# GNN kernel, first and second phases: prefetch of the kept node groups, order of the early group work, a ScalarE warm-up, and the place of the weight split

A Trainium2 kernel in raw Bass, reviewed for correctness before it was run.

## The reference

~~~python
import numpy as np
import jax
import jax.numpy as jnp
def _softmax(x, axis=-1):
    return jax.nn.softmax(x, axis=axis)
def _gelu(x):
    return jax.nn.gelu(x, approximate=True)
def _silu(x):
    return jax.nn.silu(x)
def _sigmoid(x):
    return jax.nn.sigmoid(x)
def _layernorm(x, axis=-1, eps=1e-05):
    m = jnp.mean(x, axis=axis, keepdims=True)
    v = jnp.var(x, axis=axis, keepdims=True)
    return (x - m) / jnp.sqrt(v + eps)
def _scatter_add(tgt, idx, src, axis=0):
    return tgt.at[idx].add(src)
def _segment_sum(src, seg, n):
    return jax.ops.segment_sum(src, seg, n)
kernel_name = 'mk_gnn_preln_d2_gnn_r64_19785d'
def setup_inputs(seed: int=0):
    np.random.seed(seed)
    _w = jnp.asarray
    def _rec_inputs():
        import jax
        import jax.numpy as jnp
        _gk = jax.random.key(seed)
        x = -0.0002117 + 1 * jax.random.normal(jax.random.fold_in(_gk, 1), (50000, 256), jnp.float32)
        src = jax.random.randint(jax.random.fold_in(_gk, 2), (12500,), 0, 50000, jnp.int32)
        dst = jnp.minimum((50000 * jax.random.uniform(jax.random.fold_in(_gk, 3), (12500,)) ** 2.0).astype(jnp.int32), 49999)
        _o = jnp.argsort(dst, stable=True)
        src = src[_o]
        dst = dst[_o]
        edge_attr_256 = -5.16925e-05 + 1.00005 * jax.random.normal(jax.random.fold_in(_gk, 13), (12500, 256), jnp.float32)
        return (x, src, dst, edge_attr_256)
    x, src, dst, edge_attr_256 = _rec_inputs()
    def _L0_gnn_setup():
        import jax, jax.numpy as jnp
        import numpy as np
        N_NODES = 100000
        N_EDGES = 6250
        C = 256
        NUM_GRAPHS = 64
        EPS = 1e-05
        key = jax.random.key(seed)
        ks = jax.random.split(key, 12)
        x = jax.random.normal(ks[0], (N_NODES, C), dtype=jnp.float32)
        edge_index = jax.random.randint(ks[1], (2, N_EDGES), 0, N_NODES, dtype=jnp.int32)
        edge_attr = jax.random.normal(ks[2], (N_EDGES, C), dtype=jnp.float32)
        batch = jnp.sort(jax.random.randint(ks[3], (N_NODES,), 0, NUM_GRAPHS, dtype=jnp.int32))
        s1 = 1.0 / np.sqrt(C)
        s2 = 1.0 / np.sqrt(2 * C)
        W1 = jax.random.normal(ks[4], (C, 2 * C), dtype=jnp.float32) * s1
        b1 = jnp.zeros((2 * C,), dtype=jnp.float32)
        bn_gamma = jnp.ones((2 * C,), dtype=jnp.float32)
        bn_beta = jnp.zeros((2 * C,), dtype=jnp.float32)
        W2 = jax.random.normal(ks[5], (2 * C, C), dtype=jnp.float32) * s2
        b2 = jnp.zeros((C,), dtype=jnp.float32)
        ln_w = jnp.ones((C,), dtype=jnp.float32)
        ln_b = jnp.zeros((C,), dtype=jnp.float32)
        gn_w = jnp.ones((C,), dtype=jnp.float32)
        gn_b = jnp.zeros((C,), dtype=jnp.float32)
        gn_ms = jnp.ones((C,), dtype=jnp.float32)
        return dict(x=x, edge_index=edge_index, edge_attr=edge_attr, batch=batch, W1=W1, b1=b1, bn_gamma=bn_gamma, bn_beta=bn_beta, W2=W2, b2=b2, ln_w=ln_w, ln_b=ln_b, gn_w=gn_w, gn_b=gn_b, gn_ms=gn_ms)
    _L0_gnn_all = _L0_gnn_setup()
    _L0_gnn_in = {k: v for k, v in _L0_gnn_all.items() if k in ('W1', 'b1', 'bn_gamma', 'bn_beta', 'W2', 'b2', 'ln_w', 'ln_b', 'gn_w', 'gn_b', 'gn_ms')}
    del _L0_gnn_all
    def _L1_gnn_setup():
        import jax, jax.numpy as jnp
        import numpy as np
        N_NODES = 10000
        N_EDGES = 5000
        D = 256
        key = jax.random.key(seed)
        k_x, k_w, k_m, k_s, k_d = jax.random.split(key, 5)
        x = jax.random.normal(k_x, (N_NODES, D), dtype=jnp.float32)
        W = jax.random.normal(k_w, (D, D), dtype=jnp.float32)
        M = jax.random.normal(k_m, (D, D), dtype=jnp.float32)
        edge_src = jax.random.randint(k_s, (N_EDGES,), 0, N_NODES, dtype=jnp.int64)
        edge_dst = jax.random.randint(k_d, (N_EDGES,), 0, N_NODES, dtype=jnp.int64)
        return {'x': x, 'W': W, 'M': M, 'edge_src': edge_src, 'edge_dst': edge_dst}
    _L1_gnn_all = _L1_gnn_setup()
    _L1_gnn_in = {k: v for k, v in _L1_gnn_all.items() if k in ('W', 'M')}
    del _L1_gnn_all
    return {'x': x, 'src': src, 'dst': dst, 'edge_attr_256': edge_attr_256, 'L0_gnn_W1': _L0_gnn_in['W1'], 'L0_gnn_b1': _L0_gnn_in['b1'], 'L0_gnn_bn_gamma': _L0_gnn_in['bn_gamma'], 'L0_gnn_bn_beta': _L0_gnn_in['bn_beta'], 'L0_gnn_W2': _L0_gnn_in['W2'], 'L0_gnn_b2': _L0_gnn_in['b2'], 'L0_gnn_ln_w': _L0_gnn_in['ln_w'], 'L0_gnn_ln_b': _L0_gnn_in['ln_b'], 'L0_gnn_gn_w': _L0_gnn_in['gn_w'], 'L0_gnn_gn_b': _L0_gnn_in['gn_b'], 'L0_gnn_gn_ms': _L0_gnn_in['gn_ms'], 'L1_gnn_W': _L1_gnn_in['W'], 'L1_gnn_M': _L1_gnn_in['M']}
def reference(x, src, dst, edge_attr_256, L0_gnn_W1, L0_gnn_b1, L0_gnn_bn_gamma, L0_gnn_bn_beta, L0_gnn_W2, L0_gnn_b2, L0_gnn_ln_w, L0_gnn_ln_b, L0_gnn_gn_w, L0_gnn_gn_b, L0_gnn_gn_ms, L1_gnn_W, L1_gnn_M):
    import jax
    import jax.numpy as jnp
    def _L0_gnn_ref(x, edge_index, edge_attr, batch, W1, b1, bn_gamma, bn_beta, W2, b2, ln_w, ln_b, gn_w, gn_b, gn_ms):
        import jax, jax.numpy as jnp
        import numpy as np
        N_NODES = 100000
        N_EDGES = 6250
        C = 256
        NUM_GRAPHS = 64
        EPS = 1e-05
        src, dst = (edge_index[0], edge_index[1])
        msg = jax.nn.relu(x[src] + edge_attr)
        agg = jnp.zeros_like(x).at[dst].add(msg)
        h = x + agg
        h = h @ W1 + b1
        mu = jnp.mean(h, axis=0)
        var = jnp.mean((h - mu) ** 2, axis=0)
        h = (h - mu) / jnp.sqrt(var + EPS) * bn_gamma + bn_beta
        h = jax.nn.relu(h) @ W2 + b2
        cnt = jax.ops.segment_sum(jnp.ones((h.shape[0],), h.dtype), batch, NUM_GRAPHS)
        denom = jnp.maximum(cnt, 1.0) * C
        mean_g = jax.ops.segment_sum(h.sum(axis=1), batch, NUM_GRAPHS) / denom
        h = h - mean_g[batch][:, None]
        var_g = jax.ops.segment_sum((h * h).sum(axis=1), batch, NUM_GRAPHS) / denom
        h = h * jax.lax.rsqrt(var_g + EPS)[batch][:, None] * ln_w + ln_b
        cnt_c = jnp.maximum(cnt, 1.0)[:, None]
        mean = jax.ops.segment_sum(h, batch, NUM_GRAPHS) / cnt_c
        out = h - mean[batch] * gn_ms
        var2 = jax.ops.segment_sum(out * out, batch, NUM_GRAPHS) / cnt_c
        out = out * jax.lax.rsqrt(var2 + EPS)[batch] * gn_w + gn_b
        out = jax.nn.relu(out)
        return x + out
    def _L1_gnn_ref(x, W, M, edge_src, edge_dst):
        import jax, jax.numpy as jnp
        import numpy as np
        N_NODES = 10000
        N_EDGES = 5000
        D = 256
        self_term = x @ W
        msg = x @ M
        agg = jax.ops.segment_sum(msg[edge_src], edge_dst, num_segments=x.shape[0])
        return jax.nn.relu(self_term + agg)
    edge_index = jnp.stack([src, dst])
    batch0 = jnp.zeros((50000,), jnp.int32)
    h = jnp.maximum(_layernorm(x, axis=-1), 0.0)
    x = x + _L0_gnn_ref(h, edge_index, edge_attr_256, batch0, L0_gnn_W1, L0_gnn_b1, L0_gnn_bn_gamma, L0_gnn_bn_beta, L0_gnn_W2, L0_gnn_b2, L0_gnn_ln_w, L0_gnn_ln_b, L0_gnn_gn_w, L0_gnn_gn_b, L0_gnn_gn_ms)
    h = jnp.maximum(_layernorm(x, axis=-1), 0.0)
    x = x + _L1_gnn_ref(h, L1_gnn_W, L1_gnn_M, src, dst)
    return x
_drawn_inputs = setup_inputs
def setup_inputs(seed=0):
    import zlib
    import numpy as np
    out = dict(_drawn_inputs(seed))
    spreads = {'L0_gnn_b1': (0.0, 2.0),
     'L0_gnn_bn_gamma': (1.0, 0.2),
     'L0_gnn_bn_beta': (0.0, 0.276),
     'L0_gnn_b2': (0.0, 0.573),
     'L0_gnn_ln_w': (1.0, 0.6),
     'L0_gnn_ln_b': (0.0, 0.767),
     'L0_gnn_gn_w': (1.0, 0.2),
     'L0_gnn_gn_b': (0.0, 0.1),
     'L0_gnn_gn_ms': (1.0, 0.2)}
    factors = {}
    for name, (base, spread) in spreads.items():
        noise = np.random.default_rng([zlib.crc32(name.encode()), seed]).standard_normal(out[name].shape)
        drawn = base * np.exp(spread * noise) if base else spread * noise
        out[name] = jnp.asarray(drawn.astype(out[name].dtype))
    for name, factor in factors.items():
        out[name] = (out[name] * factor).astype(out[name].dtype)
    return out
~~~

## The kernel before

This version passed the check below.

Parts that the change does not touch are left out, as marked.

~~~python
import concourse.bass as bass
from concourse import mybir
from contextlib import ExitStack
import math
FP32 = mybir.dt.float32
FP32R = mybir.dt.float32r
I32 = mybir.dt.int32
ALU = mybir.AluOpType
ACT = mybir.ActivationFunctionType
NODES, CH, HID, EDGES = 50000, 256, 512, 12500
P = 128
T = 4
GC = P * T
WHOLE = NODES // GC
NG = WHOLE + 1
LAST = (NODES - WHOLE * GC) // T
COLS = NG * T
UW, RU = 24, 8
KC = CH // P
HC = HID // P
EP = P - 1
ET = -(-EDGES // EP)
EREST = EDGES - EP * (ET - 1)
ST = -(-EDGES // P)
SREST = EDGES - P * (ST - 1)
NO_ROW = 1 << 20
EPS = 1e-5
CA = CH + 16
SQ = 32
QUADS = P // SQ
# ... lines 31 to 33 left out
def ring(at, size):
    k, u, r, n = at
    assert n % size == 0
    return u % size, r * (n // size) + u // size
def is_int(k):
    return isinstance(k, int)
def inside(at, n):
# ... lines 41 to 46 left out
def columns(k):
    p, n = group_shape(k)
    return p * n
def group_rows(table, k):
    return table[bass.ds(k * GC, columns(k)), :].rearrange("(p t) c -> p t c", t=T)
def group_block(table, k):
    return table[k] if is_int(k) else table[bass.ds(k, 1)].rearrange("a p b n -> (a p) b n")
def xh_part(block):
    return block[:, 0, :].rearrange("p (t c) -> p t c", t=T)
def y_part(block):
# ... lines 57 to 69 left out
GU, EU = 6, 6
EH = EU // 2
AHEAD = 9
LAST_IDS = 10
def mixed_rounds(eng, group, edge, group_flush, edge_flush):
    def one_round(i):
        for u in range(GU):
# ... lines 77 to 93 left out
def gnn_kernel(nc, x, src, dst, edge_attr, W1, b1, bn_gamma, bn_beta, W2, b2, ln_w, ln_b,
               gn_w, gn_b, gn_ms, W, M, out):
    sum_table = nc.dram_tensor("sum_table", (ET * P, CH), FP32, kind="Internal").ap()
    id_table = nc.dram_tensor("id_table", (P * COLS, 1), I32, kind="Internal").ap()
    dst_table = nc.dram_tensor("dst_table", (ET * P,), I32, kind="Internal").ap()
    sorted_src = nc.dram_tensor("sorted_src", (ST * P, 1), I32, kind="Internal").ap()
    sorted_dst = nc.dram_tensor("sorted_dst", (ST * P, 1), I32, kind="Internal").ap()
    sorted_attr = nc.dram_tensor("sorted_attr", (ST * P, CH), FP32, kind="Internal").ap()
    xy_table = nc.dram_tensor("xy_table", (NG, P, 2, T * CH), FP32, kind="Internal").ap()
    x1_table = nc.dram_tensor("x1_table", (NODES, CH), FP32, kind="Internal").ap()
    x1d_table = nc.dram_tensor("x1d_table", (ET * P, CH), FP32, kind="Internal").ap()
    ht_table = nc.dram_tensor("ht_table", (2, QUADS, SQ, KC, QUADS, P), FP32, kind="Internal").ap()
    with ExitStack() as ctx:
        def sb(name, shape, dt=FP32, scope=ctx, side="left"):
            size = 4 * math.prod(shape[1:])
            return scope.enter_context(nc.sbuf_tensor(name, shape, dt, side=side, align_bytes=512 if size >= 512 else 64))
        weights = ctx.enter_context(ExitStack())
        phase = []
        def sem(name):
            phase.append(nc.alloc_semaphore(name))
# ... lines 114 to 118 left out
        bank = [ctx.enter_context(nc.psum_tensor(f"bank{i}", [P, 512], FP32)) for i in range(2)]
        pair = [ctx.enter_context(nc.psum_tensor(f"pair{i}", [P, 2, 512], FP32)) for i in range(3)]
# ... lines 121 to 130 left out
        WM = sb("WM", [P, 2, KC, CH])
# ... lines 132 to 155 left out
        SC = 8
        CW = ST * P // SC
# ... lines 158 to 222 left out
        G, B = bank[0], (bank[1], pair[2][:, 1, :])
        tot_ps = pair[0][:, 0, 0:CH]
        GH = 3
# ... lines 226 to 290 left out
        N = float(NODES)
        bn_ready = sem("bn_ready")
        sums_made = sem("sums_made")
        NU = 4
        AU = 2
        KEPT = 2 * NU
        MOST = NG - 7
# ... lines 298 to 333 left out
        HIGH_BY_ACT = (0, 2)
# ... lines 335 to 342 left out
        with ExitStack() as scope, nc.Block() as block:
# ... lines 344 to 350 left out
            WT = r32[:].rearrange("p a b -> p (a b)")[:, 2 * CH:2 * CH + KC * HID].rearrange(
# ... lines 352 to 356 left out
            def xbuf(k):
                return xh_part(xy_kept[:, k, :, :]) if stays(k) else xr2[:, k % NU, :, :]
            def ybuf(k):
                return y_part(xy_kept[:, k, :, :]) if stays(k) else yr[:, k % AU, :, :]
            def turned_part(k, c, n):
                if by_tensor(k):
# ... lines 363 to 367 left out
            def _(sp):
                def group(at):
                    if not inside(at, NG):
                        return
# ... lines 372 to 374 left out
                    after(sp, h_done, k - GU + 1)
                    sp.dma_start(xr[0:p, s, 0:n, :], group_rows(x, k)).then_inc(x_in[s], 16)
                def edge(at):
                    if inside(at, ET):
                        t = at[0]
                        s, _ = ring(at, EU)
                        after(sp, msg_done, t - EU + 1)
                        n = EREST if is_int(t) and t == ET - 1 else EP
                        lead = 0 if is_int(t) and t == 0 else 1
                        here = bass.ds(t * EP - lead, n + lead)
                        sp.dma_start(e_ea[1 - lead:1 + n, s, :], edge_attr[here, :],
                                     cond=unsorted_sp < 1).then_inc(ea_in[s], 16)
                        sp.dma_start(e_ea[1 - lead:1 + n, s, :], sorted_attr[here, :],
                                     cond=unsorted_sp > 0).then_inc(ea_in[s], 16)
                        sp.dma_start(e_bc[:, s, :], dst_columns(t)).then_inc(ea_in[s], 16)
                    at = back(at, 8)
                    if inside(at, ET):
                        t = at[0]
                        s, _ = ring(at, EU)
                        sp.wait_ge(tot_kept, t + 1)
                        sp.dma_start(sum_table[bass.ds(t * P, P), :], e_tot[:, s, 0:CH]).then_inc(sum_out[s], 16)
                sp.wait_ge(pads, 1)
                full = EP * (ET - 1)
                for tile, table, shift in ((dst_rows, dst, 0), (src_rows, src, 0)):
                    sp.dma_start(tile[0:ET - 1, 1:P],
                                 table[shift:shift + full].rearrange("(t p) -> t p", p=EP)).then_inc(idx_loaded, 16)
                    sp.dma_start(tile[ET - 1:ET, 1:1 + EREST - shift],
                                 table[full + shift:EDGES].rearrange("(a p) -> a p", a=1)).then_inc(idx_loaded, 16)
                group((0, 0, 0, GU))
                sp.wait_ge(no_rows_made, 1)
                sp.dma_start(id_table.rearrange("(p t) a -> p (t a)", t=COLS), no_rows[:]).then_inc(ids_clear, 16)
                for k in range(1, 4):
                    group((k, k, 0, GU))
                sp.wait_ge(flag_made, 1)
                unsorted_sp = sp.value_load(unsorted[0:1, 0:1], min_val=0, max_val=1)
# ... lines 410 to 412 left out
                                               (next_rows, sorted_dst, 1)):
                        sp.dma_start(tile[0:ET - 1, 1:P], table[shift:shift + full, :].rearrange(
                            "(t p) a -> t (p a)", p=EP)).then_inc(rows_again, 16)
                        sp.dma_start(tile[ET - 1:ET, 1:1 + EREST - shift], table[full + shift:EDGES, :].rearrange(
                            "(a p) b -> a (p b)", a=1)).then_inc(rows_again, 16)
                    sp.wait_ge(rows_again, 96)
                sp.wait_ge(rows_float, 1)
                sp.dma_start(dst_table.rearrange("(t p) -> t p", p=P), dst_rows[:]).then_inc(dst_out, 16)
                for k in range(4, GU):
                    group((k, k, 0, GU))
                sp.dma_start(W1s[:], W1.rearrange("(k p) n -> p k n", p=P)).then_inc(split_loaded, 16)
                sp.dma_start(W2s[:], W2.rearrange("(k p) n -> p k n", p=P)).then_inc(split_loaded, 16)
                sp.wait_ge(dst_out, 16)
                sp.wait_ge(index_made, 1)
                for k in range(GU, AHEAD):
                    group((k, k % GU, k // GU, GU))
                mixed_rounds(sp, group, edge, 0, 8)
                def load_turned(k):
                    if not exists(k) or by_tensor(k):
                        return
                    if k == 3:
                        sp.wait_ge(q_made, 1)
                    sp.wait_ge(ht_out[k % 2], 16 * QUADS * exchanges(k))
                    after(sp, tl_kept, k - 1)
                    sp.dma_start(staged[k % 2], ht_table[k % 2].rearrange("b p c q n -> (b p) (c q n)")
                                 ).then_inc(ht_in[k % 2], 16)
                def load_rows(k):
                    if not exists(k):
                        return
# ... lines 442 to 444 left out
                    else:
                        sp.wait_ge(xh_out[k % NU], 16 * (k // NU - KEPT // NU))
                    sp.dma_start(xbuf(k)[0:p, 0:n, :], group_rows(x, k)).then_inc(x2_in[k % NU], 16)
                def store_rows(k):
                    if not exists(k) or stays(k):
                        return
                    p, n = group_shape(k)
                    sp.wait_ge(xh2_done, k + 1)
                    sp.dma_start(xh_part(group_block(xy_table, k))[0:p, 0:n, :],
                                 xbuf(k)[0:p, 0:n, :]).then_inc(xh_out[k % NU], 16)
                def store_y(k):
# ... lines 456 to 464 left out
                    sp.wait_ge(blocks_made, blocks_until(k))
                    after(sp, ht_in[k % 2], 16 * (exchanges(k) - 1))
                    for q in range(QUADS):
                        sp.dma_start(ht_table[k % 2, :, :, :, q, :].rearrange("b p c n -> p c b n"),
                                     blocks[q * SQ:(q + 1) * SQ, :].rearrange("p (c b n) -> p c b n", c=KC, b=QUADS)
                                     ).then_inc(ht_out[k % 2], 16)
                def clear_slots(t):
                    if not 0 <= t < ET:
                        return
                    if t == 0:
                        sp.wait_ge(blank_made, 1)
                    sp.dma_start(x1d_table[t * P:(t + 1) * P, :], blank[:]).then_inc(slots_clear, 16)
                pass
                for k in range(3):
                    load_rows(k)
                sp.wait_ge(ids_clear, 16)
                sp.wait_ge(ids_set, 1)
                sp.dma_start(ids[:, 0:COLS], id_table.rearrange("(p t) a -> p (t a)", t=COLS)).then_inc(ids_in, 16)
                sp.wait_ge(corr_done, ET)
                for s in range(EU):
                    sp.wait_ge(sum_out[s], 16 * (-(-(ET - s) // EU)))
                for k in range(-2, NG + 3):
                    load_turned(k + 2)
                    load_rows(k + 5)
                    store_rows(k + 2)
                    store_y(k - 2)
                    clear_slots(k - 1)
# ... lines 492 to 609 left out
            def _(act):
                def group(at):
                    one = back(at, 1)
                    if inside(one, NG):
# ... lines 614 to 618 left out
                        act.activation(sd[0:p, s, 0:n], mv[0:p, s, 0:n, 1], ACT.Sqrt,
                                       bias=eps[0:p, :]).then_inc(sd_done, 1)
                    two = back(at, 2)
                    if inside(two, NG):
# ... lines 623 to 626 left out
                        act.wait_ge(nb_done, k + 1)
                        after(act, gram_done, k - GH + 1)
                        for j in range(n):
                            last = act.activation(hr[0:p, h, j, 0:CH], xr[0:p, s, j, :], ACT.Relu,
                                                  bias=nmr[0:p, bass.ds(k * T + j, 1)],
                                                  scale=rstd[0:p, bass.ds(k * T + j, 1)])
                        last.then_inc(h_done, 1)
# ... lines 634 to 641 left out
                def edge(at):
                    if is_int(at[0]) and at[0] == 4:
                        carry((0, 0, 0, EU), True)
                    five = back(at, 5)
# ... lines 646 to 655 left out
                    if inside(one, ET):
# ... lines 657 to 659 left out
                        after(act, erc_done, t - EU + 1)
                        act.activation(esd[:, s, :], emv[:, s, :, 1], ACT.Sqrt,
                                       bias=eps[:]).then_inc(esd_done, 1)
                    two = back(at, 2)
                    if inside(two, ET):
# ... lines 665 to 668 left out
                        after(act, q_done, t - EU + 1)
                        act.activation(e_hs[:, s, :], e_s[:, s, :], ACT.Relu,
                                       bias=enb[:, s, 0:1], scale=er[:, s, 0:1])
                        act.activation(e_hd[:, s, 0:CH], e_d[:, s, :], ACT.Relu,
                                       bias=enb[:, s, 1:2], scale=er[:, s, 1:2]).then_inc(ehn_done, 1)
                act.wait_ge(pads, 1)
                full = EP * (ET - 1)
                act.dma_start(next_rows[0:ET - 1, 1:P],
                              dst[1:1 + full].rearrange("(t p) -> t p", p=EP)).then_inc(idx_loaded, 16)
                act.dma_start(next_rows[ET - 1:ET, 1:EREST],
                              dst[full + 1:EDGES].rearrange("(a p) -> a p", a=1)).then_inc(idx_loaded, 16)
                act.wait_ge(consts, 1)
                for k in range(AHEAD):
                    group((k, k % GU, k // GU, GU))
                row = 0
                for v, n in ((b1, 4), (bn_gamma, 4), (bn_beta, 4), (b2, 2), (ln_w, 2), (ln_b, 2),
                             (gn_w, 2), (gn_b, 2), (gn_ms, 2)):
                    act.dma_start(vec_rows[row:row + n, :], v.rearrange("(t p) -> t p", p=P)).then_inc(vec_loaded, 16)
                    row += n
                mixed_rounds(act, group, edge, 2, 5)
                def norm(k):
                    if not exists(k):
                        return []
                    p, n = group_shape(k)
                    def piece(j):
                        if j == 0:
                            act.wait_ge(x2_in[k % NU], 16 * (k // NU + 1))
                            after(act, h2_done, k - AU + 1)
                            after(act, xh2_done, k - AU + 1)
                        one = act.activation(hr2[0:p, k % AU, j, :], xbuf(k)[0:p, j, :], ACT.Relu,
                                             bias=nmr[0:p, k * T + j:k * T + j + 1],
                                             scale=rstd[0:p, k * T + j:k * T + j + 1])
                        if j == n - 1:
                            one.then_inc(h2n_done, 1)
                    return [lambda j=j: piece(j) for j in range(n)]
                def hidden(k, m):
# ... lines 705 to 708 left out
                    act.wait_ge(z_made, k * HC + m + 1)
                    act.activation(r32[:, m, 0:n], z_ps[m][:, 0:n], ACT.Relu, bias=bnC[:, m:m + 1],
                                   scale=bnA[:, m:m + 1]).then_inc(r_kept, 1)
                def high(k, m):
# ... lines 713 to 718 left out
                def keep_y(k):
# ... lines 720 to 727 left out
                    for c in range(KC):
                        last = act.activation(ybuf(k)[:, c, 0:n], y_ps[s][c][:, 0:n], ACT.Identity,
                                              bias=b2v[:, c:c + 1])
                    last.then_inc(y_kept, 1)
                def keep_high(k):
# ... lines 733 to 779 left out
                act.wait_ge(var_made, 1)
                act.activation(small[:, 4, :], small[:, 3, :], ACT.Sqrt, bias=eps[:]).then_inc(sdev_made, 1)
                keep_high(0)
                act.wait_ge(bn_ready, 1)
# ... lines 784 to 787 left out
            def _(dve):
                def group(at):
                    if inside(at, NG):
                        k = at[0]
# ... lines 792 to 798 left out
                    if inside(two, NG):
# ... lines 800 to 802 left out
                        dve.wait_ge(sd_done, k + 1)
                        dve.reciprocal(rstd[0:p, bass.ds(k * T, n)], sd[0:p, s, 0:n]).then_inc(rc_done, 1)
                    one = back(at, 1)
                    if inside(one, NG):
# ... lines 807 to 890 left out
                dve.memset(mean_of[:], 1.0 / CH)
                dve.memset(eps[:], EPS)
                dve.memset(zeros[:], 0.0).then_inc(consts, 1)
                dve.wait_ge(ones_made, 1)
# ... lines 895 to 898 left out
                dve.reduce_max(falls[:, P:P + 1], falls[:, 1:P], axis=mybir.AxisListType.X).then_inc(falls_made, 1)
                group((0, 0, 0, GU))
                dve.wait_ge(falls_turned, 1)
                dve.reduce_max(any_fall[:], pair[1][0:1, 1, 0:ET], axis=mybir.AxisListType.X).then_inc(falls_made, 1)
# ... lines 903 to 905 left out
                with dve.If(dve.value_load(unsorted[0:1, 0:1], min_val=0, max_val=1) > 0):
# ... lines 907 to 909 left out
                    for c in range(SC):
                        dve.tensor_scalar(edge_no[:, c, :], edge_id[:, 0:ST], float(c * CW), None, ALU.subtract)
                    dve.tensor_copy(order_f[:], order_i[:]).then_inc(keys_made, 1)
                    dve.wait_ge(keys_made, 1)
                    for c in range(SC):
# ... lines 915 to 920 left out
                        with dve.Fori(0, ST) as t:
                            done = c * ST * 3 + t * 3
                            dve.scalar_tensor_tensor(out=apart[:], in0=keys[:], scalar=key[:, bass.ds(t, 1)],
                                                     in1=order_f[:], op0=ALU.subtract,
                                                     op1=ALU.add).then_inc(steps_made, 1)
                            dve.wait_ge(steps_made, done + 1)
# ... lines 927 to 932 left out
                    for c in range(1, SC):
                        dve.tensor_tensor(counts[:, 0, :], counts[:, 0, :], counts[:, c, :],
                                          ALU.add).then_inc(steps_made, 1)
                        dve.wait_ge(steps_made, SC * ST * 3 + c)
                    dve.tensor_copy(place[:, :, 0], counts[:, 0, :]).then_inc(places_made, 1)
                    dve.wait_ge(rows_again, 96)
                dve.tensor_copy(dst_rows[:, 0:1], dst_rows[:, P - 1:P])
                dve.tensor_copy(next_rows[:, 0:1], dst_rows[:, P - 1:P]).then_inc(ends_made, 1)
                dve.wait_ge(ends_made, 1)
                dve.tensor_copy(rows_f[:, 0, :], src_rows[:])
                dve.tensor_copy(rows_f[:, 1, :], dst_rows[:])
                dve.tensor_copy(rows_f[:, 2, :], next_rows[:]).then_inc(rows_float, 1)
                group((1, 1, 0, GU))
                dve.wait_ge(turned, 1)
                dve.tensor_copy(src_f[:], pair[1][:, 0, 0:ET])
                dve.tensor_copy(dst_f[:], pair[1][:, 0, P:P + ET])
                dve.tensor_copy(next_f[:], pair[1][:, 0, 2 * P:2 * P + ET])
                dve.memset(prev_last[:, 0:1], -1.0)
                dve.tensor_copy(prev_last[:, 1:ET], pair[1][:, 1, 0:ET - 1]).then_inc(idx_chain, 1)
                dve.wait_ge(idx_chain, 1)
                dve.tensor_copy(index[:, :, 0], src_f[:])
                dve.tensor_copy(index[:, :, 1], dst_f[:]).then_inc(pairs_made, 1)
                dve.tensor_tensor(last_of[:], dst_f[:], next_f[:], ALU.not_equal).then_inc(idx_chain, 1)
                dve.tensor_copy(carry_key[:], dst_f[:])
                dve.tensor_copy(own_key[:], dst_f[:]).then_inc(idx_chain, 1)
                dve.wait_ge(idx_chain, 3)
                dve.tensor_copy(carry_key[0:1, :], prev_last[0:1, :])
                dve.memset(own_key[0:1, :], -1.0)
                dve.tensor_scalar(key_tmp[:], last_of[:], -float(NO_ROW), float(NO_ROW), ALU.mult,
                                  ALU.add).then_inc(idx_chain, 1)
                dve.wait_ge(idx_chain, 4)
                dve.tensor_tensor(key_tmp[:], key_tmp[:], dst_f[:], ALU.add).then_inc(idx_chain, 1)
                dve.wait_ge(idx_chain, 5)
                dve.tensor_copy(index[:, :, 2], key_tmp[:])
                dve.wait_ge(pool_consts, 1)
                dve.tensor_copy(index[:, :, 3], edge_id[:])
                dve.tensor_scalar(real_edge[:], dst_f[:], float(NODES), 2.0, ALU.is_lt, ALU.mult).then_inc(idx_chain, 1)
                dve.wait_ge(idx_chain, 6)
                dve.memset(er_factor[:, :, 0], 1.0)
                dve.tensor_tensor(er_factor[:, :, 1], last_of[:], real_edge[:], ALU.mult)
                dve.scalar_tensor_tensor(out=once_last[:], in0=last_of[:], scalar=0.5, in1=real_edge[:],
                                         op0=ALU.mult, op1=ALU.mult).then_inc(index_made, 1)
                dve.wait_ge(index_made, 1)
                node = index[:, :, 2]
                dve.tensor_scalar(parts[:, 0, :], node, 2, P - 1, ALU.logical_shift_right, ALU.bitwise_and)
                dve.tensor_scalar(parts[:, 1, :], node, 9, 2, ALU.logical_shift_right, ALU.logical_shift_left)
                dve.tensor_scalar(parts[:, 2, :], node, T - 1, None, ALU.bitwise_and)
                dve.tensor_scalar(parts[:, 3, :], node, 16, 16, ALU.logical_shift_right,
                                  ALU.logical_shift_left).then_inc(spot_parts, 1)
                dve.wait_ge(spot_parts, 1)
                dve.scalar_tensor_tensor(out=parts[:, 0, :], in0=parts[:, 0, :], scalar=float(COLS),
                                         in1=parts[:, 1, :], op0=ALU.mult, op1=ALU.add)
                dve.tensor_tensor(parts[:, 2, :], parts[:, 2, :], parts[:, 3, :], ALU.add).then_inc(spot_parts, 1)
                dve.wait_ge(spot_parts, 2)
                dve.tensor_tensor(spot[:], parts[:, 0, :], parts[:, 2, :], ALU.add).then_inc(spots_made, 1)
                for k in range(2, GU):
                    group((k, k, 0, GU))
                dve.wait_ge(split_loaded, 32)
                dve.tensor_copy(W1h[:], W1s[:])
                dve.tensor_copy(W2h[:], W2s[:]).then_inc(split_done, 1)
                dve.wait_ge(split_done, 1)
                dve.tensor_tensor(W1l[:], W1s[:], W1h[:].bitcast(FP32), ALU.subtract)
                dve.tensor_tensor(W2l[:], W2s[:], W2h[:].bitcast(FP32), ALU.subtract)
                dve.wait_ge(index_made, 1)
                for k in range(GU, AHEAD):
                    group((k, k % GU, k // GU, GU))
                mixed_rounds(dve, group, edge, 2, 6)
                dve.wait_ge(vec_turned, 1)
                dve.tensor_copy(vec[:], pair[2][:, 0, 0:24])
                def add(k):
                    if not exists(k):
                        return
                    s = k % AU
                    p, n = group_shape(k)
                    dve.wait_ge(h2n_done, k + 1)
                    dve.wait_ge(a2_in[s], 16 * T * (k // AU) + 16 * n)
# ... lines 1009 to 1025 left out
                def keep_low(k):
# ... lines 1027 to 1030 left out
                    for c in range(KC):
                        last = dve.tensor_tensor(nodes_of(tL[:, k % 2, c, 0:n], k), turned_part(k, c, n),
                                                 nodes_of(tH[:, k % 2, c, 0:n].bitcast(FP32), k), ALU.subtract)
                    last.then_inc(tl_kept, 1)
                def stats(k, c):
# ... lines 1036 to 1055 left out
                def low(k, m):
# ... lines 1057 to 1064 left out
                    dve.tensor_tensor(rL[:, k % 2, m, 0:n], r32[:, m, 0:n], rH[:, k % 2, m, 0:n].bitcast(FP32),
                                      ALU.subtract).then_inc(rl_kept, 1)
                def first_step():
                    keep_low(0)
# ... lines 1069 to 1098 left out
                def link(ins):
                    count[0] += 1
                    ins.then_inc(c0, 1)
                    dve.wait_ge(c0, count[0])
                dve.wait_ge(d_copied, 1)
                for o, g, f in ((0, 0, 1.0), (P, P, 2.0), (3 * P, CH + 1, 1.0)):
                    dve.scalar_tensor_tensor(out=Dm[:, o:o + P], in0=G[:, g:g + P], scalar=f / N,
                                             in1=Dm[:, o:o + P], op0=ALU.mult, op1=ALU.add)
                for j in range(2):
                    last = dve.scalar_tensor_tensor(out=mh[:, j:j + 1], in0=sums[:, 2 + j:3 + j], scalar=1.0,
                                                    in1=sums[:, j:j + 1], op0=ALU.mult, op1=ALU.add)
                last.then_inc(d_made, 1)
                dve.wait_ge(t_made, 1)
                for j in range(KC):
                    last = dve.tensor_tensor(WT[:, j, :], W1s[:, j, :], pair[0][:, j, :], ALU.mult)
                last.then_inc(wt_made, 1)
                add(0)
                dve.wait_ge(q_made, 1)
                link(dve.tensor_copy(small[:, 0:2, :], pair[1][:, 0, 0:8].rearrange("p (a b) -> p a b", a=2)))
                zq, zm = small[:, 0, :], small[:, 1, :]
                link(dve.tensor_tensor(small[:, 2, :], zm, zm, ALU.mult))
                link(dve.tensor_tensor(small[:, 2, :], zq, small[:, 2, :], ALU.subtract))
                dve.tensor_scalar(small[:, 3, :], small[:, 2, :], 0.0, None, ALU.max).then_inc(var_made, 1)
                link(dve.tensor_tensor(small[:, 5, :], zm, b1v, ALU.add))
                link(dve.tensor_tensor(small[:, 5, :], b1v, small[:, 5, :], ALU.subtract))
                dve.wait_ge(sdev_made, 1)
                link(dve.reciprocal(small[:, 6, :], small[:, 4, :]))
                link(dve.tensor_tensor(bnA[:], small[:, 6, :], gammav, ALU.mult))
                link(dve.tensor_tensor(small[:, 7, :], bnA[:], small[:, 5, :], ALU.mult))
                dve.tensor_tensor(bnC[:], small[:, 7, :], betav, ALU.add).then_inc(bn_ready, 1)
                first_step()
                for k in range(1, NG + 2):
                    step(k)
            @block.tensor
            def _(pe):
                pe.wait_ge(consts, 1)
# ... lines 1135 to 1138 left out
                def add(o, a, b):
                    return pe.matmul(o, a, b, start=False, stop=False, skip_group_check=True)
                def group(at):
                    at = back(at, 3)
                    if not inside(at, NG):
# ... lines 1144 to 1148 left out
                    for j in range(n):
                        h = hr[0:p, s, j, 0:CH + 1]
                        add(G[:, 0:CH + 1], h[:, 0:P], h)
                        last = add(G[:, CH + 1:CH + 2 + P], h[:, P:CH], h[:, P:CH + 1])
                    last.then_inc(gram_done, 1)
                def edge(at):
                    seven = back(at, 7)
# ... lines 1156 to 1201 left out
                def hidden(k, m):
# ... lines 1203 to 1207 left out
                    after(pe, r_kept, (k - 1) * HC + m + 1)
                    parts = [(w, t, c) for w, t in ((W1h, tH), (W1l, tH), (W1h, tL)) for c in range(KC)]
                    for i, (w, t, c) in enumerate(parts):
                        last = pe.matmul(z_ps[m][:, 0:n], w[:, c, m * P:(m + 1) * P], t[:, k % 2, c, 0:n],
                                         start=i == 0, stop=i == len(parts) - 1)
                    last.then_inc(z_made, 1)
                def output(k, m):
# ... lines 1215 to 1217 left out
                    if m == 0:
                        if k + 1 < NG and by_tensor(k + 1):
                            pe.wait_ge(tl_kept, k + 2)
                        after(pe, y_kept, k - 1)
                    pe.wait_ge(rl_kept, k * HC + m + 1)
                    for c in range(KC):
                        for i, (w, t) in enumerate(((W2h, rH), (W2l, rH), (W2h, rL))):
                            last = pe.matmul(y_ps[k % 2][c][:, 0:n], w[:, m, c * P:(c + 1) * P], t[:, k % 2, m, 0:n],
                                             start=m == 0 and i == 0, stop=m == HC - 1 and i == 2)
                    if m == HC - 1:
                        last.then_inc(y_made, 1)
                def step(k):
                    for m in range(HC):
                        hidden(k, m)
                        if m == 0:
                            turn(k + 1)
                        output(k - 1, m)
                pe.wait_ge(d_made, 1)
                for o in range(KC):
                    for l in range(KC):
                        last = pe.matmul(pair[0][:, o, :], Dm[:, l * CH + o * P:l * CH + o * P + P],
                                         W1s[:, l, :], start=l == 0, stop=l == KC - 1)
                last.then_inc(t_made, 1)
                for m in range(HC):
                    for l in range(KC):
                        pe.matmul(pair[1][:, 0, 4 + m:5 + m], W1s[:, l, m * P:m * P + P], mh[:, l:l + 1],
                                  start=l == 0, stop=l == KC - 1)
                pe.wait_ge(wt_made, 1)
                for m in range(HC):
                    for l in range(KC):
                        last = pe.matmul(pair[1][:, 0, m:m + 1], WT[:, l, m * P:m * P + P], ones[:],
# ... lines 1249 to 1268 left out
        RL = 12
        OL = 4
        TURNED = (NG - 4, NG - 2)
        LEAD = 10
        ALL = NG
# ... lines 1274 to 1294 left out
        XS = 56
        XU = 28
        LATE = 36
        XH = 7
        FOUR = 4
# ... lines 1300 to 1325 left out
        with ExitStack() as scope, nc.Block() as block:
# ... lines 1327 to 1372 left out
            def _(sp):
                def load(at):
# ... lines 1375 to 1384 left out
                    if is_int(k) and k == NG - 1:
                        sp.dma_start(xh_part(xy_slot(s))[0:p, 0:n, :], xh_part(here)[0:p, 0:n, :]).then_inc(xy_in[s], 16)
                        sp.dma_start(y_part(xy_slot(s))[:, :, 0:c], y_part(here)[:, :, 0:c]).then_inc(xy_in[s], 16)
                    else:
                        sp.dma_start(xy_slot(s), here).then_inc(xy_in[s], 16)
                def step(at):
                    two = back(at, 2)
                    if inside(two, NG):
# ... lines 1393 to 1395 left out
                        sp.wait_ge(x1_done, k + 1)
                        sp.dma_start(group_rows(x1_table, k), x1r[0:p, s, 0:n, :]).then_inc(x1_out[s], 16)
                    ahead = back(at, -LEAD)
                    if not is_int(ahead[0]) or ahead[0] >= RL:
                        load(ahead)
                    late = back(at, 8)
                    if inside(late, NG):
# ... lines 1403 to 1405 left out
                        sp.wait_ge(o_done, k + 1)
                        sp.dma_start(group_rows(out, k), orr[0:p, s, 0:n, :]).then_inc(o_out[s], 16)
                for k in range(KEPT, RL):
                    load((k, k, 0, UW))
# ... lines 1410 to 1501 left out
            def _(act):
                def step(at):
# ... lines 1504 to 1516 left out
                    if inside(three, NG):
# ... lines 1518 to 1522 left out
                        act.activation(sd[0:p, s, 0:n], mv[0:p, s, 0:n, 1], ACT.Sqrt,
                                       bias=eps[0:p, :]).then_inc(sd3_done, 1)
                    six = back(at, 6)
                    if inside(six, NG):
# ... lines 1527 to 1546 left out
                act.wait_ge(v1_made, 1)
                act.activation(row[4], row[3], ACT.Sqrt, bias=eps[:]).then_inc(s1_made, 1)
                act.wait_ge(v2_made, 1)
                act.activation(row[10], row[9], ACT.Sqrt, bias=eps[:]).then_inc(s2_made, 1)
                act.wait_ge(gn_ready, 1)
                def edge_step(at):
                    one = back(at, 1)
                    if inside(one, ET):
# ... lines 1555 to 1557 left out
                        after(act, rc4_done, t - XU + 1)
                        act.activation(esd[:, s, :], emv[:, s, :, 1], ACT.Sqrt, bias=eps[:]).then_inc(sd4_done, 1)
                    four = back(at, 4)
                    if inside(four, ET):
# ... lines 1562 to 1568 left out
                    if inside(two, ET):
# ... lines 1570 to 1577 left out
                        act.activation(e_hd[:, h, :], e_d[:, s, :], ACT.Relu,
                                       bias=enb[:, s, 1:2], scale=er[:, s, 1:2]).then_inc(hn4_done, 1)
                for k in range(NG + 5):
                    step((k, k % UW, k // UW, UW))
# ... lines 1582 to 1589 left out
            def _(dve):
                def step(at):
# ... lines 1592 to 1607 left out
                    if inside(four, NG):
# ... lines 1609 to 1612 left out
                        after(dve, h1_done, k - RU + 1)
                        dve.reciprocal(r3[0:p, s, 0:n], sd[0:p, s, 0:n]).then_inc(rc3_done, 1)
                    two = back(at, 2)
                    if inside(two, NG):
# ... lines 1617 to 1660 left out
                E, V = ymv[:, :, 0], ymv[:, :, 1]
# ... lines 1662 to 1867 left out
_INS = ['x', 'src', 'dst', 'edge_attr_256', 'L0_gnn_W1', 'L0_gnn_b1', 'L0_gnn_bn_gamma', 'L0_gnn_bn_beta',
        'L0_gnn_W2', 'L0_gnn_b2', 'L0_gnn_ln_w', 'L0_gnn_ln_b', 'L0_gnn_gn_w', 'L0_gnn_gn_b', 'L0_gnn_gn_ms',
        'L1_gnn_W', 'L1_gnn_M']
def kernel(**inputs):
# ... lines 1872 to 1877 left out
    for name in _INS:
        a = _np.ascontiguousarray(inputs[name])
        arrays[f"in_{name}"] = a
        args.append(nc.dram_tensor(f"in_{name}", a.shape, _mybir.dt.from_np(a.dtype), kind="ExternalInput").ap())
    out = nc.dram_tensor("out", (NODES, CH), _mybir.dt.float32, kind="ExternalOutput").ap()
# ... lines 1883 to 1886 left out
~~~

## The change

The change shortens the start of the node phase and the hand-over to the dense phase. SP loads the first three kept groups while the last edge tiles drain, and issues groups 6 to 8 before it waits for the index work. VectorE spreads groups 1 to 5 through its index chain, and ScalarE runs one early `Sqrt` so that the table load leaves the critical path. The high/low split of `W1` and `W2` moves into the gaps of the batch-norm algebra, and `add(0)` moves behind `var_made`.

~~~diff
--- before.py
+++ after.py
@@ -386,8 +386,12 @@
                                      cond=unsorted_sp < 1).then_inc(ea_in[s], 16)
                         sp.dma_start(e_ea[1 - lead:1 + n, s, :], sorted_attr[here, :],
                                      cond=unsorted_sp > 0).then_inc(ea_in[s], 16)
                         sp.dma_start(e_bc[:, s, :], dst_columns(t)).then_inc(ea_in[s], 16)
+                    if is_int(at[0]) and at[0] == ET + 1:
+                        sp.wait_ge(gram_done, NG)
+                        for k in range(3):
+                            sp.dma_start(xh_part(xy_kept[:, k, :, :]), group_rows(x, k)).then_inc(x2_in[k], 16)
                     at = back(at, 8)
                     if inside(at, ET):
                         t = at[0]
                         s, _ = ring(at, EU)
@@ -421,12 +425,12 @@
                 for k in range(4, GU):
                     group((k, k, 0, GU))
                 sp.dma_start(W1s[:], W1.rearrange("(k p) n -> p k n", p=P)).then_inc(split_loaded, 16)
                 sp.dma_start(W2s[:], W2.rearrange("(k p) n -> p k n", p=P)).then_inc(split_loaded, 16)
+                for k in range(GU, AHEAD):
+                    group((k, k % GU, k // GU, GU))
                 sp.wait_ge(dst_out, 16)
                 sp.wait_ge(index_made, 1)
-                for k in range(GU, AHEAD):
-                    group((k, k % GU, k // GU, GU))
                 mixed_rounds(sp, group, edge, 0, 8)
                 def load_turned(k):
                     if not exists(k) or by_tensor(k):
                         return
@@ -473,11 +477,8 @@
                         return
                     if t == 0:
                         sp.wait_ge(blank_made, 1)
                     sp.dma_start(x1d_table[t * P:(t + 1) * P, :], blank[:]).then_inc(slots_clear, 16)
-                pass
-                for k in range(3):
-                    load_rows(k)
                 sp.wait_ge(ids_clear, 16)
                 sp.wait_ge(ids_set, 1)
                 sp.dma_start(ids[:, 0:COLS], id_table.rearrange("(p t) a -> p (t a)", t=COLS)).then_inc(ids_in, 16)
                 sp.wait_ge(corr_done, ET)
@@ -677,8 +678,9 @@
                               dst[1:1 + full].rearrange("(t p) -> t p", p=EP)).then_inc(idx_loaded, 16)
                 act.dma_start(next_rows[ET - 1:ET, 1:EREST],
                               dst[full + 1:EDGES].rearrange("(a p) -> a p", a=1)).then_inc(idx_loaded, 16)
                 act.wait_ge(consts, 1)
+                act.activation(sd[:, 0, 0:1], eps[:], ACT.Sqrt, bias=eps[:])
                 for k in range(AHEAD):
                     group((k, k % GU, k // GU, GU))
                 row = 0
                 for v, n in ((b1, 4), (bn_gamma, 4), (bn_beta, 4), (b2, 2), (ln_w, 2), (ln_b, 2),
@@ -941,9 +943,10 @@
                 dve.wait_ge(ends_made, 1)
                 dve.tensor_copy(rows_f[:, 0, :], src_rows[:])
                 dve.tensor_copy(rows_f[:, 1, :], dst_rows[:])
                 dve.tensor_copy(rows_f[:, 2, :], next_rows[:]).then_inc(rows_float, 1)
-                group((1, 1, 0, GU))
+                for k in range(1, 4):
+                    group((k, k, 0, GU))
                 dve.wait_ge(turned, 1)
                 dve.tensor_copy(src_f[:], pair[1][:, 0, 0:ET])
                 dve.tensor_copy(dst_f[:], pair[1][:, 0, P:P + ET])
                 dve.tensor_copy(next_f[:], pair[1][:, 0, 2 * P:2 * P + ET])
@@ -951,8 +954,9 @@
                 dve.tensor_copy(prev_last[:, 1:ET], pair[1][:, 1, 0:ET - 1]).then_inc(idx_chain, 1)
                 dve.wait_ge(idx_chain, 1)
                 dve.tensor_copy(index[:, :, 0], src_f[:])
                 dve.tensor_copy(index[:, :, 1], dst_f[:]).then_inc(pairs_made, 1)
+                group((4, 4, 0, GU))
                 dve.tensor_tensor(last_of[:], dst_f[:], next_f[:], ALU.not_equal).then_inc(idx_chain, 1)
                 dve.tensor_copy(carry_key[:], dst_f[:])
                 dve.tensor_copy(own_key[:], dst_f[:]).then_inc(idx_chain, 1)
                 dve.wait_ge(idx_chain, 3)
@@ -971,8 +975,9 @@
                 dve.memset(er_factor[:, :, 0], 1.0)
                 dve.tensor_tensor(er_factor[:, :, 1], last_of[:], real_edge[:], ALU.mult)
                 dve.scalar_tensor_tensor(out=once_last[:], in0=last_of[:], scalar=0.5, in1=real_edge[:],
                                          op0=ALU.mult, op1=ALU.mult).then_inc(index_made, 1)
+                group((5, 5, 0, GU))
                 dve.wait_ge(index_made, 1)
                 node = index[:, :, 2]
                 dve.tensor_scalar(parts[:, 0, :], node, 2, P - 1, ALU.logical_shift_right, ALU.bitwise_and)
                 dve.tensor_scalar(parts[:, 1, :], node, 9, 2, ALU.logical_shift_right, ALU.logical_shift_left)
@@ -984,17 +989,8 @@
                                          in1=parts[:, 1, :], op0=ALU.mult, op1=ALU.add)
                 dve.tensor_tensor(parts[:, 2, :], parts[:, 2, :], parts[:, 3, :], ALU.add).then_inc(spot_parts, 1)
                 dve.wait_ge(spot_parts, 2)
                 dve.tensor_tensor(spot[:], parts[:, 0, :], parts[:, 2, :], ALU.add).then_inc(spots_made, 1)
-                for k in range(2, GU):
-                    group((k, k, 0, GU))
-                dve.wait_ge(split_loaded, 32)
-                dve.tensor_copy(W1h[:], W1s[:])
-                dve.tensor_copy(W2h[:], W2s[:]).then_inc(split_done, 1)
-                dve.wait_ge(split_done, 1)
-                dve.tensor_tensor(W1l[:], W1s[:], W1h[:].bitcast(FP32), ALU.subtract)
-                dve.tensor_tensor(W2l[:], W2s[:], W2h[:].bitcast(FP32), ALU.subtract)
-                dve.wait_ge(index_made, 1)
                 for k in range(GU, AHEAD):
                     group((k, k % GU, k // GU, GU))
                 mixed_rounds(dve, group, edge, 2, 6)
                 dve.wait_ge(vec_turned, 1)
@@ -1107,19 +1103,26 @@
                 for j in range(2):
                     last = dve.scalar_tensor_tensor(out=mh[:, j:j + 1], in0=sums[:, 2 + j:3 + j], scalar=1.0,
                                                     in1=sums[:, j:j + 1], op0=ALU.mult, op1=ALU.add)
                 last.then_inc(d_made, 1)
+                dve.wait_ge(split_loaded, 32)
+                dve.tensor_copy(W1h[:], W1s[:]).then_inc(split_done, 1)
+                dve.wait_ge(split_done, 1)
+                dve.tensor_tensor(W1l[:], W1s[:], W1h[:].bitcast(FP32), ALU.subtract)
                 dve.wait_ge(t_made, 1)
                 for j in range(KC):
                     last = dve.tensor_tensor(WT[:, j, :], W1s[:, j, :], pair[0][:, j, :], ALU.mult)
                 last.then_inc(wt_made, 1)
-                add(0)
+                dve.tensor_copy(W2h[:], W2s[:]).then_inc(split_done, 1)
+                dve.wait_ge(split_done, 2)
+                dve.tensor_tensor(W2l[:], W2s[:], W2h[:].bitcast(FP32), ALU.subtract)
                 dve.wait_ge(q_made, 1)
                 link(dve.tensor_copy(small[:, 0:2, :], pair[1][:, 0, 0:8].rearrange("p (a b) -> p a b", a=2)))
                 zq, zm = small[:, 0, :], small[:, 1, :]
                 link(dve.tensor_tensor(small[:, 2, :], zm, zm, ALU.mult))
                 link(dve.tensor_tensor(small[:, 2, :], zq, small[:, 2, :], ALU.subtract))
                 dve.tensor_scalar(small[:, 3, :], small[:, 2, :], 0.0, None, ALU.max).then_inc(var_made, 1)
+                add(0)
                 link(dve.tensor_tensor(small[:, 5, :], zm, b1v, ALU.add))
                 link(dve.tensor_tensor(small[:, 5, :], b1v, small[:, 5, :], ALU.subtract))
                 dve.wait_ge(sdev_made, 1)
                 link(dve.reciprocal(small[:, 6, :], small[:, 4, :]))
@@ -1232,8 +1235,9 @@
                         if m == 0:
                             turn(k + 1)
                         output(k - 1, m)
                 pe.wait_ge(d_made, 1)
+                pe.wait_ge(split_loaded, 32)
                 for o in range(KC):
                     for l in range(KC):
                         last = pe.matmul(pair[0][:, o, :], Dm[:, l * CH + o * P:l * CH + o * P + P],
                                          W1s[:, l, :], start=l == 0, stop=l == KC - 1)
~~~

## The check

The check is the build for the chip, then a run in the instruction-level simulator with its race detector on. The run must end, and the outputs must be finite and agree with the reference within bounds. The ways it can end:

A. it passes
B. a data race: two accesses to the same memory (SBUF, PSUM or DRAM) that nothing orders, a PSUM bank conflict among them
C. a semaphore race: a wait that different increments can meet, or an increment or clear that is not ordered with a wait and can change what the wait sees
D. deadlock or hang: instructions wait on each other for ever, whether the build finds the cycle, the simulator stops, or the run times out
E. NaN or inf turns up in an output or on the way
F. wrong values: finite, but they differ from the reference by more than the check allows
G. a read of memory that was never written or still holds another tile's data, or an access out of bounds
H. the build refuses the kernel: no space, an operand or instruction that the hardware rules do not allow, or a check of the builder such as low-precision accumulation
I. the chip stops the program with an error

## The review, before the run

Sizes: NG = 98, ET = 99, AHEAD = 9, GU = EU = 6, NU = 4.

**Early loads into `xy_kept[0..2]`.**
- The trigger is `at[0] == ET + 1`, which is 100. The tail must use Python ints, because `t == ET - 1` is already tested that way, and a flush of 8 should carry it to 106. It therefore fires once.
- If a group and an edge advance together, SP issues group 97 at step 88, and PE finishes its Gram sums at step 91 (`back(at, 3)`). Before step 100 SP has already waited for `tot_kept` 92, so `wait_ge(gram_done, NG)` asks for nothing that SP still has to issue.
- That wait orders the loads behind every reader of `xr` and `hr`: bn statistics, then `h_done`, then `gram_done`.
- It does not order them behind the last edges, 92 to 98 among them. If these slots shared bytes with edge buffers, this would be a race. Three slots are 3 × 8 KiB = 24 KiB, exactly the size of `xr`, which fits an overlay on `xr`. The allocations are not shown.
- `x2_in[0..2]` still receive one increment of 16 each for the first use, because the old `load_rows(0..2)` calls are gone.

**SP groups 6 to 8.** They wait for `h_done` 1, 2 and 3. The two waits they overtake issue nothing, so SP blocks no more than before.

**VectorE groups 1 to 5.**
- Groups 1 to 3 are loaded before `flag_made`; groups 4 and 5 follow `rows_float`, which VectorE has already raised.
- `group(5)` needs `sd_done` 4, so ScalarE must reach group 3's `Sqrt` stage. On the way it does h(0) and h(1), which need `nb_done` 2. With GH = 3 neither waits for `gram_done`, so PE is not in the chain.
- If `nb_done` came from GpSimd after a wait on `index_made`, `group(4)` would deadlock. A flush of 2 and the reciprocal's `rc_done` suggest that VectorE makes it. The line is hidden.

**ScalarE warm-up.**
- `act.activation(sd[:, 0, 0:1], eps[:], ...)` follows `consts`, so `eps` is written. The value is sqrt(2e-5), which is finite.
- Group 0 later overwrites `sd[:, 0, :]` on the same engine with no semaphore on the first write. This is write after write only. VectorE reads after `sd_done`, which the second write raises, and the kernel relies throughout on in-order completion within an engine. It fails only if the detector demands a wait between two writes of one engine.

**Weight split.**
- `split_done` goes to 1 after `W1h` and to 2 after `W2h`; each low part waits for its own count.
- `W1s` used to reach PE through VectorE's early wait; now `pe.wait_ge(split_loaded, 32)` covers it. Two DMAs of 16 make 32, so the wait means both have landed.
- `W1h` and `W1l` precede `wt_made`, which PE waits for. `W2h` and `W2l` precede the first `rl_kept`, which `output` waits for.
- `W2s` now lives until after `wt_made`. If `staged` reused it, `load_turned` would follow `tl_kept` or the exchange of h2, which should come after `add(0)`; both are later on VectorE than `W2l`. Any other overlay of `W2s` is out of sight.

**`add(0)` behind `var_made`.**
- PE's visible path from `d_made` through `wt_made` to the last statistics product does not use h2.
- ScalarE's `sdev_made` depends only on `var_made` and earlier work, so the later wait in VectorE is met.
- `link` counts only its own `c0` increments.

**Numerics.** The same operations run on the same operands.

**Least trust:** the early write into `xy_kept[0..2]` while edge tiles are still live, then the unsynchronised double write of `sd`.

Chances: A 63, B 19, C 2, D 7, E 1, F 3, G 2, H 2, I 1.

Forecast: A

## The result

The version failed with a data race.

~~~text
RaceCondition: Single-core race (core 0)
WRITE(sd) without proper synchronization with prior op WRITE(sd) which is Activation instruction #3, but this WRITE is only synchronized with Activation instructions through #0.
Prior Instruction I-5256 : ACT Activation wait:S[consts]>=1 out=[dt.float32@sd_set:[[24, 128], [1, 1]]] in=[dt.float32@eps_set:[[1, 128], [1, 1]], dt.float32@eps_set:[[1, 128], [1, 1]], 1, 0] func=ActivationFunctionType.Sqrt 
Current Instruction I-5258 : ACT Activation wait:S[var_done]>=1 out=[dt.float32@sd_set:[[24, 128], [1, 4]]] in=[dt.float32@mv_set+1:[[48, 128], [2, 4]], dt.float32@eps_set:[[1, 128], [1, 1]], 1, 0] func=ActivationFunctionType.Sqrt  update:S[sd_done]++1
~~~

## The repair

A later version passed the same check. Against the failing version:

~~~diff
--- before.py
+++ after.py
@@ -673,19 +673,19 @@
                         act.activation(e_hd[:, s, 0:CH], e_d[:, s, :], ACT.Relu,
                                        bias=enb[:, s, 1:2], scale=er[:, s, 1:2]).then_inc(ehn_done, 1)
                 act.wait_ge(pads, 1)
                 full = EP * (ET - 1)
                 act.dma_start(next_rows[0:ET - 1, 1:P],
                               dst[1:1 + full].rearrange("(t p) -> t p", p=EP)).then_inc(idx_loaded, 16)
                 act.dma_start(next_rows[ET - 1:ET, 1:EREST],
                               dst[full + 1:EDGES].rearrange("(a p) -> a p", a=1)).then_inc(idx_loaded, 16)
                 act.wait_ge(consts, 1)
-                act.activation(sd[:, 0, 0:1], eps[:], ACT.Sqrt, bias=eps[:])
+                act.activation(mh[:, 0:1], eps[:], ACT.Sqrt, bias=eps[:])
                 for k in range(AHEAD):
                     group((k, k % GU, k // GU, GU))
                 row = 0
                 for v, n in ((b1, 4), (bn_gamma, 4), (bn_beta, 4), (b2, 2), (ln_w, 2), (ln_b, 2),
                              (gn_w, 2), (gn_b, 2), (gn_ms, 2)):
                     act.dma_start(vec_rows[row:row + n, :], v.rearrange("(t p) -> t p", p=P)).then_inc(vec_loaded, 16)
                     row += n
                 mixed_rounds(act, group, edge, 2, 5)
                 def norm(k):
~~~

## Why

The change puts one instruction on ScalarE ahead of its group loop:

`act.activation(sd[:, 0, 0:1], eps[:], ACT.Sqrt, bias=eps[:])`

It writes element 0 of `sd` slot 0 on all 128 partitions. It carries no `then_inc`, so it raises no semaphore itself.

The next writer of those bytes is the Sqrt in `group`: `act.activation(sd[0:p, s, 0:n], mv[0:p, s, 0:n, 1], ACT.Sqrt, bias=eps[0:p, :]).then_inc(sd_done, 1)`. It runs for `one = back(at, 1)`, so the call with k = 1 handles group 0, in slot s = 0.

The message shows the pair. The prior output is `sd_set:[[24, 128], [1, 1]]` and the current output is `sd_set:[[24, 128], [1, 4]]`. Both have no offset. The row of 24 elements is GU × T = 6 × 4, so the current write covers slot 0 with four values, and the first of the four is the warm-up's element. The wait `S[var_done]>=1` fits group 0.

What could order the two writes is a wait by ScalarE on a semaphore whose raising depends on the warm-up.
- `var_done` comes from the group statistics, which need group 0's load and not the warm-up.
- The warm-up raises nothing. In the printed lines no ScalarE instruction between it and group 0's Sqrt raises anything either.
- So no value that ScalarE can wait for at that point covers the warm-up.

The detector says the same: the earlier write is Activation instruction #3, and the later one is "only synchronized with Activation instructions through #0". Program order alone was not credited for this pair. Reuse of an output slot is normally covered in this kernel: the edge Sqrt in the same block waits with `after(act, erc_done, t - EU + 1)`. The warm-up added a first writer outside that scheme.

The repair is one line. The warm-up now writes `mh[:, 0:1]`. That removes the unordered double write of `sd` by ScalarE, and the early Sqrt is kept.

`mh` has a later writer too, VectorE's `dve.scalar_tensor_tensor(out=mh[:, j:j + 1], ...)`. By then VectorE has passed `dve.wait_ge(sd_done, k + 1)` for the groups. Each `sd_done` increment comes from a ScalarE instruction behind the warm-up, so this pair is ordered by a semaphore. PE reads `mh` only after `d_made`. The unordered pair is therefore gone, not hidden from the check.

Nothing else differs between the failing and the passing version. The early loads into `xy_kept`, the order of the SP groups, the spread VectorE groups, the moved weight split with its `split_done` counts, and the later `add(0)` all remain in the version that passed. They have nothing to do with this failure.

Giving the warm-up its own increment and waiting for it before the first group should also work (not run). Removing the warm-up should work as well (not run). The evidence does not settle how the tool numbers the instructions up to #3.

## On a chip

Nothing shown measures two unsynchronised ScalarE writes of one address; the Trainium skill's page "PSUM — Partial Sum Buffer" says that ScalarE's queue is strict FIFO, which makes a reversed order unlikely but does not promise it. If the warm-up's write did land last and before VectorE's reciprocal read the slot, sqrt(2e-5) ≈ 0.0045 would replace the deviation of the t = 0 node of group 0 on each of the 128 partitions, and those rows would be normalised wrongly.

## The review in hindsight

The review reached the exact pair and worked out both writes, but closed the doubt with this: "the kernel relies throughout on in-order completion within an engine". That holds for increments: the `then_inc` on the last instruction of a run stands for those before it, as with `h_done`. It does not show that a second write to the same bytes needs no wait, and the printed code has VectorE wait in such a place.

VectorE copies `carry_key[:]` and `own_key[:]`, the latter raising `idx_chain` to 3, then executes `dve.wait_ge(idx_chain, 3)` before it overwrites row 0 of both. The read of `last_of` that follows needs only the value 2. The third increment is there for two writes by one engine to the same bytes. `link` also waits on VectorE for VectorE's own increments.

The sentence "VectorE reads after `sd_done`, which the second write raises" is true, but it orders the reader and says nothing about the two writers. The useful question was which increment the warm-up raises, and the answer on the line is none.

The review did state the condition, "It fails only if the detector demands a wait between two writes of one engine", and listed the place second among the least trusted. It still gave B 19 and forecast A. Its first suspicion, the loads into `xy_kept`, remains in the version that passed.

## What to carry to other kernels

When an instruction is added only for its side effect, such as an early table load, treat its output as a real write. List the next writer of those bytes and name the wait or explicit drain between them, even if both are on ScalarE, because this detector did not accept program order alone between two ScalarE writes. A candidate for such an output is a buffer that holds nothing live, that nothing reads before its next writer, and whose next writer already waits for a later increment made by a compute instruction of that engine; check its earlier users and any buffer that shares its bytes as well. Before accepting "same engine, in order", look for places where the kernel makes an engine wait for its own earlier write.
